# Decoder layer: mixture of experts, cross-attention and quantised feed-forward

A Trainium2 kernel in raw Bass, and a series of changes to it. Each change is traced through the code, then its result is given.

After the expert phase, cross-attention runs over 8 pairs of token tiles and a quantised feed-forward over 16 tiles. The helper `steps` overlaps three stages, with `s1`, `s2` and `s3` working on neighbouring pairs or tiles; two steps stand in front of a two-fold unrolled `Fori` and two behind it. TensorE, VectorE (`dve`), ScalarE (`act`) and GpSimd (`pool`) each run their own queue, with `x_sb` as the residual in SBUF and fixed PSUM banks for matmul results. Every order between queues is a semaphore count. Many dependent `dve` instructions in these two phases are ordered by `Chain`, which counts increments of `attn_chain` or `ffn_chain` and, in `link`, waits for the count issued so far.

## The inputs

The reference program's inputs, by name, type and shape:

~~~text
x: float32 [16, 128, 256]
ctx_2048: float32 [16, 128, 256]
L0_attn_Wg: float32 [8, 256, 256]
L0_attn_Wd: float32 [8, 128, 256]
L0_attn_Ng: float32 [8, 256]
L0_attn_Nd: float32 [8, 128]
L0_attn_sWg: float32 [256, 256]
L0_attn_sWd: float32 [128, 256]
L0_attn_sNg: float32 [256]
L0_attn_sNd: float32 [128]
L0_attn_gate_norm_w: float32 [256]
L0_attn_W_gate: float32 [256, 8]
L0_attn_W_shared_gate: float32 [256, 1]
L0_xattn_theta_w: float32 [64, 128]
L0_xattn_theta_b: float32 [64]
L0_xattn_phi_w: float32 [64, 128]
L0_xattn_phi_b: float32 [64]
L0_xattn_g_w: float32 [64, 128]
L0_xattn_g_b: float32 [64]
L0_xattn_ln_gamma: float32 [64, 256]
L0_xattn_ln_beta: float32 [64, 256]
L0_xattn_out_w: float32 [128, 64]
L0_xattn_out_b: float32 [128]
L0_ffn_w1: float32 [1024, 256]
L0_ffn_w2: float32 [1024, 256]
L0_ffn_w3: float32 [256, 1024]
~~~

## The kernel

This version passes the check below. Parts that the changes do not touch are left out, as marked.

~~~python
from contextlib import ExitStack
import concourse.bass as bass
from concourse import mybir
ALU = mybir.AluOpType
ACT = mybir.ActivationFunctionType
AX = mybir.AxisListType
F32 = mybir.dt.float32
BF16 = mybir.dt.bfloat16
I32 = mybir.dt.int32
P = 128
MAGIC = 12582912.0
LN_EPS = 1e-5
BIT_EPS = 1e-8
RMS_EPS = 1e-6
LEAST = 1e-5
LEVELS = 127.0
def decoder_layer(
    nc: bass.Bass, x, ctx_in, Wg, Wd, Ng, Nd, sWg, sWd, sNg, sNd, gnw, W_gate, W_sgate,
    theta_wT, theta_b, phi_wT, phi_b, g_wT, g_b, gamma, beta, out_wT, out_b, w1T, w2T, w3T, out,
):
    NT, S, H = x.shape
    assert S == P and H == 2 * P
    T = NT * P
    E = W_gate.shape[1]
    I = sWd.shape[0]
    L = theta_wT.shape[1]
    F = w1T.shape[1]
    CAP = min(int(1.5 * I), T // E)
    ND = 16
    DH = CAP // ND
    SLOTS = E * CAP
    ST = SLOTS // P
    Q = E * DH
    RT = P // ND
    ROW = H + 4
    KH = H // P
    G = 4
    SG = NT // G
    XG = ST // G
    HALF = F // 2
    FK = F // P
    assert CAP % ND == 0 and P % ND == 0 and SLOTS % P == 0 and Q <= P and I == P and 2 * L == P and HALF == 512
    rows_dram = nc.dram_tensor("centred_rows", (T, ROW), F32, kind="Internal").ap()
    y_dram = nc.dram_tensor("expert_rows", (SLOTS, H), F32, kind="Internal").ap()
    C_WG, C_WD, C_SG, C_SD, C_W = 0, E, 2 * E, 2 * E + 1, 2 * E + 2
    NCOL = 2 * E + 5
    with ExitStack() as stack:
        def sb(name, shape, dt=F32):
            return stack.enter_context(nc.sbuf_tensor(name, shape, dt))
        def sem(name):
            return stack.enter_context(nc.semaphore(name))
        bank = [stack.enter_context(nc.psum_tensor(f"bank{i}", [P, 512], F32)) for i in range(8)]
        class Region:
            def __init__(self, name, floats):
                self.whole, self.at, self.size = sb(name, [P, floats]), 0, floats
# ... lines 56 to 234 left out
        (a_x, a_mv, a_var, a_rstd, a_nmr, a_xln, a_theta, a_thsb, a_phi, a_phsb, a_g, a_gsb, a_s, a_max, a_exp,
         a_rinv, a_pn, a_pT, a_pTsb, a_tx, a_st, a_stps, a_stsb, a_tvar, a_trstd, a_h1, a_h2, a_h3, a_wo, a_res,
         a_xout) = (
            sem("a_" + n) for n in (
                "x", "mv", "var", "rstd", "nmr", "xln", "theta", "thsb", "phi", "phsb", "g", "gsb", "s", "max",
                "exp", "rinv", "pn", "pT", "pTsb", "tx", "st", "stps", "stsb", "tvar", "trstd", "h1", "h2", "h3",
                "wo", "res", "xout"))
        attn_chain = sem("attn_chain")
        (f_var, f_c, f_f1, f_a, f_qm, f_t1, f_qT, f_up, f_sg, f_h, f_sq, f_amax, f_v, f_r, f_f2, f_hm, f_t3, f_hT,
         f_down, f_o) = (
            sem("f_" + n) for n in (
                "var", "c", "f1", "a", "qm", "t1", "qT", "up", "sg", "h", "sq", "amax", "v", "r", "f2", "hm", "t3",
                "hT", "down", "o"))
        ffn_chain = sem("ffn_chain")
        out_done = [sem("out_even"), sem("out_odd")]
        groups = [("shared", g) for g in range(SG)] + [("expert", g) for g in range(XG)]
        NGR = len(groups)
        def experts_of(tile):
            found = []
            for e in range(E):
                lo, hi = max(e * CAP, tile * P), min((e + 1) * CAP, (tile + 1) * P)
                if lo < hi:
                    found.append((e, lo - tile * P, hi - tile * P))
            return found
        NP = NT // 2
        class Chain:
            def __init__(self, eng, semaphore, per):
                self.eng, self.sem, self.per, self.base, self.k, self.fixed = eng, semaphore, per, 0, 0, 0
            def start(self, base=None):
                self.base, self.k = (self.fixed if base is None else base), 0
            def end(self, counted=True):
                if counted:
                    self.fixed += self.k
            def mark(self, ins):
                self.k += 1
                ins.then_inc(self.sem, 1)
            def pause(self):
                self.k += 1
                self.eng.sem_inc(self.sem, 1)
            def link(self, ins):
                self.mark(ins)
                self.eng.wait_ge(self.sem, self.base + self.k)
        def steps(eng, step, n, chain=None):
            if chain:
                chain.start()
            step(-1, 1, True, False, False)
            step(0, 0, True, True, False)
            if chain:
                chain.end()
            with eng.Fori(0, (n - 2) // 2) as i:
                for u in range(2):
                    if chain:
                        chain.start(chain.fixed + chain.per * (2 * i + u))
                    step(2 * i + 1 + u, (1 + u) % 2, True, True, True)
                    assert not chain or chain.k == chain.per, chain.k
            if chain:
                chain.fixed += chain.per * (n - 2)
                chain.start()
            step(n - 1, (n - 1) % 2, False, True, True)
            step(n, n % 2, False, False, True)
        AW = 7 + 3 + 6
        def ctx_count(p, q):
            return (p + 2) * 8 if q == 0 else (p + 3) * 8
        def out_free(eng, j, q):
            if isinstance(j, int):
                if j >= 2:
                    eng.wait_ge(out_done[q], 16 * (j // 2))
            else:
                eng.wait_ge(out_done[q], (j - q) * 8)
        def free(eng, semaphore, value):
            if not isinstance(value, int) or value > 0:
                eng.wait_ge(semaphore, value)
        block = stack.enter_context(nc.Block())
        @block.sync
        def _(sp):
# ... lines 310 to 313 left out
            sp.dma_start(gate_raw[:, :, E:E + 1], W_sgate.rearrange("(k p) e -> p k e", p=P),
                         allow_slow_non_contiguous=True).then_inc(gate_in, 16)
            sp.dma_start(gnw_sb[:, :], gnw.rearrange("(k p) -> p k", p=P), allow_slow_non_contiguous=True).then_inc(gate_in, 16)
            sp.dma_start(swg_f[:, :, :], sWg.rearrange("(k p) n -> p k n", p=P)).then_inc(sw_in, 16)
            sp.dma_start(swd_f[:, :], sWd).then_inc(sw_in, 16)
# ... lines 319 to 336 left out
            for src, a in ((theta_b, 0), (phi_b, 1), (g_b, 2)):
                for half in range(2):
                    sp.dma_start(abias[half * L:half * L + L, a:a + 1], src.rearrange("(p a) -> p a", a=1))\
                        .then_inc(aw_in, 16)
            sp.dma_start(abias[:, 3:4], out_b.rearrange("(p a) -> p a", a=1)).then_inc(aw_in, 16)
            for dst, src in ((theta_w, theta_wT), (phi_w, phi_wT), (g_w, g_wT)):
                sp.dma_start(dst[:, :], src).then_inc(aw_in, 16)
            sp.wait_ge(e_dn, NGR)
            sp.wait_ge(e_out, G * NGR)
            sp.wait_ge(e_hT, NGR)
            sp.wait_ge(y_out, 16 * XG)
            for half in range(2):
                rows_of = slice(half * L, half * L + L)
                sp.dma_start(out_w[rows_of, :], out_wT).then_inc(aw_in, 16)
                sp.dma_start(gamma_sb[rows_of, :], gamma).then_inc(aw_in, 16)
                sp.dma_start(beta_sb[rows_of, :], beta).then_inc(aw_in, 16)
            def load_ctx(p, q):
                free(sp, a_theta, p - 1)
                free(sp, a_res, p - 1)
                sp.dma_start(ctx_sb[:, q, :, :], ctx_in[bass.ds(p * 2, 2)].rearrange("b p h -> p b h"))\
                    .then_inc(ctx_here[q], 16)
# ... lines 358 to 362 left out
            def store(j, q):
                sp.wait_ge(f_o, j + 1)
                sp.dma_start(out[bass.ds(j, 1)].rearrange("b p h -> p (b h)"), fo[:, q, :]).then_inc(out_done[q], 16)
# ... lines 366 to 370 left out
        NSEG = sum(len(experts_of(t)) for t in range(ST))
        @block.gpsimd
        def _(pool):
            chained = [0]
            def link(ins):
                chained[0] += 1
                ins.then_inc(pool_chain, 1)
                pool.wait_ge(pool_chain, chained[0])
            link(nc.gpsimd.memset(ident[:, :], 0.0))
            nc.gpsimd.affine_select(out=ident[:, :], in_=ident[:, :], compare_op=ALU.not_equal, fill=1.0, base=0,
# ... lines 381 to 384 left out
            kw = dict(allow_small_or_imprecise_dtypes=True)
            nc.gpsimd.iota(digit[:, :], [[1, ND]], base=0, channel_multiplier=0, **kw).then_inc(const_pool, 1)
            nc.gpsimd.iota(token_id[:, :], [[P, NT]], base=0, channel_multiplier=1, **kw).then_inc(const_pool, 1)
            nc.gpsimd.iota(slot_base[:, :, :], [[CAP, E], [0, NT]], base=-1, channel_multiplier=0,
                           **kw).then_inc(const_pool, 1)
            nc.gpsimd.iota(first_score[:, :, :], [[-1, E], [0, NT]], base=E, channel_multiplier=0,
                           **kw).then_inc(const_pool, 1)
            nc.gpsimd.memset(minus_half[:, :], -0.5).then_inc(const_pool, 1)
            pool.wait_ge(varg_done, 3)
            pool.wait_ge(const_pool, 7)
            nc.gpsimd.tensor_tensor(tsc[:, :, :], varg[:, :, :], minus_half[:, :].rearrange("p (a j) -> p a j", a=3),
                                    ALU.pow).then_inc(tsc_done, 1)
            pool.wait_ge(rows_out, 16)
            pool.wait_ge(slot_ready, 1)
            for tile in range(ST):
                nc.gpsimd.indirect_dma_start(
                    xg[:, tile, :], None, rows_dram,
                    bass.IndirectOffsetOnAxis(ap=slot_tok[:, tile:tile + 1], axis=0)).then_inc(xg_in[tile // G], 16)
            for n in range(NGR):
                pool.wait_ge(e_v, n + 1)
                nc.gpsimd.tensor_tensor(m2[:, n % 2, 2, :], m2[:, n % 2, 1, :], minus_half[:, 0:G],
                                        ALU.pow).then_inc(e_r, 1)
            pool.wait_ge(y_out, 16 * XG)
            pool.wait_ge(choice_ready, 2)
            def gather(p):
                for j in (2 * p, 2 * p + 1):
                    for k in range(2):
                        nc.gpsimd.indirect_dma_start(
                            yg[:, k, j, :], None, y_dram,
                            bass.IndirectOffsetOnAxis(ap=tok_slot[:, k, j:j + 1], axis=0)).then_inc(yg_in[p], 16)
            gather(0)
            gather(1)
            pool.wait_ge(yg_in[0], 64)
            pool.sem_inc(y_here, 1)
            for p in range(-1, NP + 1):
                if p >= 1:
                    pool.wait_ge(a_tvar, p)
                    nc.gpsimd.tensor_tensor(tst[:, 13:14], tst[:, 12:13], minus_half[:, 0:1],
                                            ALU.pow).then_inc(a_trstd, 1)
                if p + 1 < NP:
                    pool.wait_ge(a_var, p + 2)
                    nc.gpsimd.tensor_tensor(bvar[:, (p + 1) % 2, :, 1], bvar[:, (p + 1) % 2, :, 0],
                                            minus_half[:, 0:2], ALU.pow).then_inc(a_rstd, 1)
                    pool.wait_ge(ctx_here[(p + 1) % 2], 16 * ((p + 1) // 2 + 1))
                    pool.wait_ge(a_xln, p + 2)
                    xp = x_sb[:, 2 * p + 2:2 * p + 4, :]
                    nc.gpsimd.tensor_tensor(xp, xp, ctx_sb[:, (p + 1) % 2], ALU.add).then_inc(a_res, 1)
                if p + 2 < NP:
                    pool.wait_ge(yg_in[p + 2], 64)
                    pool.sem_inc(y_here, 1)
                if p + 3 < NP:
                    gather(p + 3)
            def step(j, q, s1, s2, s3):
                if s1:
                    pool.wait_ge(f_var, j + 2)
                    nc.gpsimd.tensor_tensor(fx[:, 1 - q, 1:2], fx[:, 1 - q, 0:1], minus_half[:, 0:1],
                                            ALU.pow).then_inc(f_c, 1)
                if s2:
                    pool.wait_ge(f_v, j + 1)
                    nc.gpsimd.tensor_tensor(fu[:, q, 4:5], fu[:, q, 3:4], minus_half[:, 0:1],
                                            ALU.pow).then_inc(f_r, 1)
            steps(pool, step, NT)
        @block.vector
        def _(dve):
            chained = [0]
            def link(ins):
                chained[0] += 1
                ins.then_inc(dve_chain, 1)
                dve.wait_ge(dve_chain, chained[0])
# ... lines 454 to 492 left out
            def by_e(ap):
                return ap.unsqueeze(1).to_broadcast([P, E, NT])
# ... lines 495 to 567 left out
            nc.vector.tensor_reduce(tok_w[:, :, :], choice[:, 2:4, :, :].rearrange("p k e j -> p k j e"), AX.X,
                                    ALU.add).then_inc(choice_ready, 1)
            nc.vector.tensor_copy(tok_slot[:, :, :], tok_slot_f[:, :, :]).then_inc(choice_ready, 1)
            dve.wait_ge(sig_exp, 1)
            link(nc.vector.tensor_scalar(sig[:, 2, :], sig[:, 1, :], 1.0, None, ALU.add))
            link(nc.vector.reciprocal(sig[:, 0, :], sig[:, 2, :]))
            def weight_scales(ps, a, b):
                link(nc.vector.tensor_tensor(wmean[:, a:b], ps[:, 0:b - a], inv_count[:, a:b], ALU.mult))
                link(nc.vector.tensor_scalar(wmean[:, a:b], wmean[:, a:b], LEAST, None, ALU.max))
                nc.vector.tensor_scalar(wthr[:, 0, a:b], wmean[:, a:b], 0.5, None, ALU.mult).then_inc(dve_chain, 1)
                chained[0] += 1
                link(nc.vector.tensor_scalar(wthr[:, 1, a:b], wmean[:, a:b], -0.5, None, ALU.mult))
            quantised = [0]
            def quantise(dst, src, col, n):
                m = quantised[0]
                below = w_below[:, m % 2, 0:n]
                if m >= 2:
                    dve.wait_ge(wq_done, m - 1)
                link(nc.vector.tensor_scalar(below, src, wthr[:, 1, col:col + 1], None, ALU.is_lt))
                nc.vector.scalar_tensor_tensor(out=dst, in0=src, scalar=wthr[:, 0, col:col + 1],
                                               in1=below, op0=ALU.is_gt,
                                               op1=ALU.subtract).then_inc(wq_done, 1)
                quantised[0] += 1
# ... lines 591 to 635 left out
            def group_mid(n):
# ... lines 637 to 647 left out
                nc.vector.tensor_reduce(u[:, 3, :], hn[:, b], AX.X, ALU.max,
                                        apply_absolute_value=True).then_inc(dve_chain, 1)
                chained[0] += 1
                dve.wait_ge(e_sq, G * (n + 1))
# ... lines 652 to 675 left out
            def group_out(n):
                kind, g = groups[n]
                dve.wait_ge(e_dn, n + 1)
                for t in range(G):
                    src = bank[2 + t // 2][:, (t % 2) * H:(t % 2 + 1) * H]
                    if kind == "shared":
                        xt = x_sb[:, g * G + t, :]
                        nc.vector.scalar_tensor_tensor(out=xt, in0=src, scalar=m2[:, n % 2, 8, t:t + 1], in1=xt,
                                                       op0=ALU.mult, op1=ALU.add).then_inc(e_out, 1)
                    else:
                        nc.vector.tensor_scalar(xn[:, n % 2, t, :], src, m2[:, n % 2, 8, t:t + 1], None,
                                                ALU.mult).then_inc(e_out, 1)
# ... lines 688 to 697 left out
                group_out(n)
            dve.wait_ge(fwtot_ps, 1)
            weight_scales(bank[7], C_W, NCOL)
            dve.wait_ge(rows_out, 16)
            for i in range(3):
                for a in range(0, KH * F, 1024):
                    quantise(w_q[:, i, a:a + 1024], w_f[:, i, a:a + 1024], C_W + i, 1024)
            link(nc.vector.memset(block_mean[:, :], 0.0))
            for half in range(2):
                nc.vector.memset(block_mean[half * L:half * L + L, half * L:half * L + L], 1.0 / L)\
                    .then_inc(const_dve, 1)
            dve.wait_ge(choice_ready, 2)
            chain = Chain(dve, attn_chain, 11)
            def step(p, q, s1, s2, s3):
                link = chain.link
                if s3:
                    dve.wait_ge(a_tx, p)
                    link(nc.vector.bn_stats(tst[:, 0:6], bank[6][:, 0:H]))
                    chain.pause()
                    link(nc.vector.bn_aggr(tst[:, 6:8], tst[:, 0:6]))
                    free(dve, a_stps, p - 1)
                    link(nc.vector.tensor_scalar(tst[:, 8:9], tst[:, 6:7], abias[:, 2:3], None, ALU.add))
                    nc.vector.scalar_tensor_tensor(out=tst[:, 9:10], in0=tst[:, 8:9], scalar=tst[:, 8:9],
                                                   in1=tst[:, 7:8], op0=ALU.mult, op1=ALU.add).then_inc(a_st, 1)
                if s2:
                    for b in range(2):
                        dve.wait_ge(a_s, 2 * p + 1 + b)
                        free(dve, a_exp, 4 * p)
                        nc.vector.tensor_reduce(nmax[:, b, :], bank[2 + b][:, :].rearrange("p (c s) -> p c s", c=KH),
                                                AX.X, ALU.max, negate=True).then_inc(a_max, 1)
                if s3:
                    dve.wait_ge(a_stps, p)
                    link(nc.vector.tensor_copy(tst[:, 10:12], bank[1][:, H:H + 2]))
                    chain.mark(nc.vector.tensor_scalar(tst[:, 14:15], tst[:, 10:11], abias[:, 2:3], None,
                                                       ALU.subtract))
                    link(nc.vector.tensor_tensor(tst[:, 15:16], tst[:, 10:11], tst[:, 10:11], ALU.mult))
                    nc.vector.scalar_tensor_tensor(out=tst[:, 12:13], in0=tst[:, 11:12], scalar=LN_EPS,
                                                   in1=tst[:, 15:16], op0=ALU.add,
                                                   op1=ALU.subtract).then_inc(a_tvar, 1)
                    nc.vector.scalar_tensor_tensor(out=h1_sb[:, :], in0=bank[6][:, 0:H], scalar=tst[:, 14:15],
                                                   in1=gamma_sb[:, :], op0=ALU.subtract,
                                                   op1=ALU.mult).then_inc(a_h1, 1)
                if s1:
                    r = 1 - q
                    dve.wait_ge(y_here, p + 2)
                    for k in range(2):
                        for b in range(2):
                            j = (p + 1) * 2 + b
                            xt = x_sb[:, bass.ds(j, 1), :].rearrange("p a h -> p (a h)")
                            nc.vector.scalar_tensor_tensor(
                                out=xt, in0=yg[:, k, bass.ds(j, 1), :].rearrange("p a h -> p (a h)"),
                                scalar=tok_w[:, k, bass.ds(j, 1)], in1=xt, op0=ALU.mult,
                                op1=ALU.add).then_inc(a_x, 1)
                        if k == 0:
                            dve.wait_ge(a_x, 4 * p + 6)
                    dve.wait_ge(a_x, 4 * p + 8)
                    chain.pause()
                    for b in range(2):
                        xt = x_sb[:, bass.ds((p + 1) * 2 + b, 1), :].rearrange("p a h -> p (a h)")
                        chain.mark(nc.vector.bn_stats(bst[:, r, b, :], xt))
                    dve.wait_ge(attn_chain, chain.base + chain.k)
                    chain.pause()
                    for b in range(2):
                        nc.vector.bn_aggr(bmv[:, r, b, :], bst[:, r, b, :]).then_inc(a_mv, 1)
                    dve.wait_ge(a_mv, 2 * p + 4)
                    nc.vector.tensor_scalar(bvar[:, r, :, 0], bmv[:, r, :, 1], LN_EPS, None,
                                            ALU.add).then_inc(a_var, 1)
                if s3:
                    dve.wait_ge(a_trstd, p)
                    dve.wait_ge(a_h1, p)
                    free(dve, a_h3, p - 1)
                    nc.vector.scalar_tensor_tensor(out=h2_sb[:, :], in0=h1_sb[:, :], scalar=tst[:, 13:14],
                                                   in1=beta_sb[:, :], op0=ALU.mult, op1=ALU.add).then_inc(a_h2, 1)
                if s2:
# ... lines 772 to 774 left out
                    for b in range(2):
                        dve.wait_ge(a_rinv, 2 * p + 1 + b)
                        free(dve, a_pT, 2 * p - 1 + b)
                        for c in range(KH):
                            nc.vector.tensor_scalar(pn_sb[:, b, c, :], p_sb[:, b, c, :], rinv[:, b, c:c + 1], None,
                                                    ALU.mult).then_inc(a_pn, 1)
                if s1:
                    dve.wait_ge(a_rstd, p + 2)
                    nc.vector.scalar_tensor_tensor(out=bvar[:, r, :, 2], in0=bmv[:, r, :, 0], scalar=-1.0,
                                                   in1=bvar[:, r, :, 1], op0=ALU.mult,
                                                   op1=ALU.mult).then_inc(a_nmr, 1)
                if s3:
                    dve.wait_ge(a_wo, 2 * p)
                    dve.wait_ge(a_res, p)
                    xp = x_sb[:, bass.ds((p - 1) * 2, 2), :].rearrange("p b h -> p (b h)")
                    nc.vector.scalar_tensor_tensor(out=xp, in0=bank[7][:, :], scalar=abias[:, 3:4], in1=xp,
                                                   op0=ALU.add, op1=ALU.add).then_inc(a_xout, 1)
            dve.wait_ge(aw_in, 16 * AW)
            steps(dve, step, NP, chain)
            chain = Chain(dve, ffn_chain, 14)
            def step(j, q, s1, s2, s3):
                link = chain.link
                if s3:
                    r, u = 1 - q, fu[:, 1 - q, :]
                    dve.wait_ge(f_r, j)
                    link(nc.vector.tensor_scalar(u[:, 5:6], u[:, 4:5], fx[:, r, 6:7], None, ALU.mult))
                    link(nc.vector.tensor_scalar(u[:, 6:7], u[:, 1:2], u[:, 5:6], LEAST, ALU.mult, ALU.max))
                    link(nc.vector.reciprocal(u[:, 7:8], u[:, 6:7]))
                    nc.vector.tensor_scalar(u[:, 8:9], u[:, 7:8], LEVELS, u[:, 5:6], ALU.mult,
                                            ALU.mult).then_inc(f_f2, 1)
                    chain.mark(nc.vector.tensor_scalar(u[:, 9:10], u[:, 6:7], 1.0 / LEVELS,
                                                       wmean[:, C_W + 2:C_W + 3], ALU.mult, ALU.mult))
                if s1:
                    r = 1 - q
                    xt = x_sb[:, bass.ds(j + 1, 1), :].rearrange("p a h -> p (a h)")
                    link(nc.vector.bn_stats(fst[:, r, :], xt))
                    chain.pause()
                    link(nc.vector.bn_aggr(fmv[:, r, :], fst[:, r, :]))
                    nc.vector.tensor_scalar(fx[:, r, 0:1], fmv[:, r, 1:2], 1.0 + RMS_EPS, LN_EPS * RMS_EPS, ALU.mult,
                                            ALU.add).then_inc(f_var, 1)
                    free(dve, f_qm, j)
                    link(nc.vector.tensor_scalar(fxc[:, r, :], xt, fmv[:, r, 0:1], None, ALU.subtract))
                    link(nc.vector.tensor_reduce(fx[:, r, 2:3], fxc[:, r, :], AX.X, ALU.max,
                                                 apply_absolute_value=True))
                if s2:
                    for i in range(2):
                        dve.wait_ge(f_sg, 2 * j + 1 + i)
                        if i == 0:
                            free(dve, f_hm, j - 1)
                        nc.vector.tensor_tensor(fh[:, q, i * HALF:(i + 1) * HALF], bank[2 * i + 1][:, :],
                                                fsg[:, i, :], ALU.mult).then_inc(f_h, 1)
                if s1:
# ... lines 827 to 835 left out
                    link(nc.vector.tensor_scalar(fx[:, r, 6:7], fx[:, r, 3:4], 1.0 / LEVELS,
                                                 wmean[:, C_W + 1:C_W + 2], ALU.mult, ALU.mult))
                    chain.mark(nc.vector.tensor_tensor(fx[:, r, 8:9], fx[:, r, 6:7], fx[:, r, 6:7], ALU.mult))
                if s2:
                    u = fu[:, q, :]
                    dve.wait_ge(f_h, 2 * j + 2)
                    nc.vector.tensor_reduce(u[:, 1:2], fh[:, q, :], AX.X, ALU.max,
                                            apply_absolute_value=True).then_inc(f_amax, 1)
                    dve.wait_ge(f_sq, j + 1)
                    link(nc.vector.tensor_scalar(u[:, 2:3], u[:, 0:1], fx[:, q, 8:9], None, ALU.mult))
                    nc.vector.tensor_scalar(u[:, 3:4], u[:, 2:3], 1.0 / F, RMS_EPS, ALU.mult,
                                            ALU.add).then_inc(f_v, 1)
                if s3:
                    r = 1 - q
                    dve.wait_ge(ffn_chain, chain.base + chain.k)
                    dve.wait_ge(f_down, j)
                    xt = x_sb[:, bass.ds(j - 1, 1), :].rearrange("p a h -> p (a h)")
                    out_free(dve, j - 1, r)
                    nc.vector.scalar_tensor_tensor(out=fo[:, r, :], in0=bank[7][:, 0:H], scalar=fu[:, r, 9:10],
                                                   in1=xt, op0=ALU.mult, op1=ALU.add).then_inc(f_o, 1)
            dve.wait_ge(a_xout, NP)
            steps(dve, step, NT, chain)
        @block.scalar
        def _(act):
            def abs_sum(src, col, n):
                nc.scalar.activation(abs_out[:, 0:n], src, ACT.Abs, accum_out=wsum[:, col:col + 1])\
                    .then_inc(wsum_done, 1)
                act.wait_ge(wsum_done, abs_sum.n + 1)
                abs_sum.n += 1
# ... lines 865 to 884 left out
            def group_scale(n):
                act.wait_ge(e_f1, 2 * n + 1)
                if n >= 2:
                    act.wait_ge(e_tps, n - 1)
                for t in range(G):
                    nc.scalar.activation(qm[:, n % 2, t, :], xn[:, n % 2, t, :], ACT.Identity, bias=magic[:, 0:1],
                                         scale=m1[:, n % 2, 4, t:t + 1]).then_inc(e_qm, 1)
# ... lines 892 to 932 left out
            nc.scalar.activation(tst_act[:, 0:1], magic[:, 0:1], ACT.Exp, scale=0.0).then_inc(act_chain, 1)
            act.wait_ge(aw_in, 16 * AW)
            def step(p, q, s1, s2, s3):
                r = 1 - q
                if s2:
                    for b in range(2):
                        dve_max = 2 * p + 1 + b
                        act.wait_ge(a_max, dve_max)
                        free(act, a_pn, 4 * p)
                        for c in range(KH):
                            nc.scalar.activation(p_sb[:, b, c, :], bank[2 + b][:, c * H:(c + 1) * H], ACT.Exp,
                                                 bias=nmax[:, b, c:c + 1],
                                                 accum_out=rsum[:, b, c:c + 1]).then_inc(a_exp, 1)
                if s1:
                    act.wait_ge(a_theta, p + 2)
                    free(act, a_s, 2 * p)
                    nc.scalar.activation(th_sb[:, r, :], bank[0][:, 0:H], ACT.Identity,
                                         bias=abias[:, 0:1]).then_inc(a_thsb, 1)
                if s1:
                    act.wait_ge(a_nmr, p + 2)
                    free(act, a_g, p)
                    for b in range(2):
                        xt = x_sb[:, bass.ds((p + 1) * 2 + b, 1), :].rearrange("p a h -> p (a h)")
                        ins = nc.scalar.activation(xln[:, r, b, :], xt, ACT.Identity, bias=bvar[:, r, b, 2:3],
                                                   scale=bvar[:, r, b, 1:2])
                    ins.then_inc(a_xln, 1)
                if s2:
                    for b in range(2):
                        act.wait_ge(a_pT, 2 * p + 1 + b)
                        free(act, a_tx, p)
                        nc.scalar.activation(pT_sb[:, b].rearrange("p c t -> p (c t)"), bank[4 + b][:, :],
                                             ACT.Copy).then_inc(a_pTsb, 1)
                if s3:
                    act.wait_ge(a_h2, p)
                    free(act, a_wo, 2 * (p - 1))
                    nc.scalar.activation(h3_sb[:, :], h2_sb[:, :], ACT.Relu).then_inc(a_h3, 1)
                if s1:
                    act.wait_ge(a_phi, p + 2)
                    nc.scalar.activation(ph_sb[:, r, :], bank[0][:, H:2 * H], ACT.Identity,
                                         bias=abias[:, 1:2]).then_inc(a_phsb, 1)
                    act.wait_ge(a_g, p + 2)
                    free(act, a_tx, p)
                    nc.scalar.activation(g_sb[:, r].rearrange("p b c l -> p (b c l)"), bank[1][:, 0:H],
                                         ACT.Copy).then_inc(a_gsb, 1)
            steps(act, step, NP)
            nc.scalar.activation(tst_act[:, 1:2], magic[:, 0:1], ACT.Silu, scale=0.0).then_inc(act_chain, 1)
            def step(j, q, s1, s2, s3):
                r = 1 - q
                if s3:
                    act.wait_ge(f_f2, j)
                    free(act, f_t3, j - 1)
                    nc.scalar.activation(fhm[:, :], fh[:, r, :], ACT.Identity, bias=magic[:, 0:1],
                                         scale=fu[:, r, 8:9]).then_inc(f_hm, 1)
                if s2:
                    act.wait_ge(f_a, j + 1)
                    for i in range(2):
                        act.wait_ge(f_up, 2 * j + 1 + i)
                        free(act, f_h, 2 * j - 1 + i)
                        nc.scalar.activation(fsg[:, i, :], bank[2 * i][:, :], ACT.Silu,
                                             scale=fx[:, q, 5:6]).then_inc(f_sg, 1)
                if s1:
                    act.wait_ge(f_f1, j + 2)
                    free(act, f_t1, j)
                    nc.scalar.activation(fqm[:, r, :], fxc[:, r, :], ACT.Identity, bias=magic[:, 0:1],
                                         scale=fx[:, r, 7:8]).then_inc(f_qm, 1)
                if s3:
                    act.wait_ge(f_t3, j)
                    free(act, f_down, j - 1)
                    for i in range(2):
                        nc.scalar.activation(fhT[:, i * HALF:(i + 1) * HALF], bank[5 + i][:, :], ACT.Identity,
                                             bias=magic[:, 1:2]).then_inc(f_hT, 1)
                if s2:
                    act.wait_ge(f_h, 2 * j + 2)
                    free(act, f_v, j - 1)
                    nc.scalar.activation(fsq[:, q, :], fh[:, q, :], ACT.Square,
                                         accum_out=fu[:, q, 0:1]).then_inc(f_sq, 1)
                if s1:
                    act.wait_ge(f_t1, j + 2)
                    free(act, f_up, 2 * j)
                    nc.scalar.activation(fqT[:, r].rearrange("p k t -> p (k t)"), bank[4][:, 0:H], ACT.Identity,
                                         bias=magic[:, 1:2]).then_inc(f_qT, 1)
            steps(act, step, NT)
        @block.tensor
        def _(pe):
# ... lines 1017 to 1040 left out
            nc.tensor.matmul(bank[3][:, 0:E * NT], after_bf[:, :], mask[:, :, :].rearrange("p e j -> p (e j)"),
                             start=False, stop=True).then_inc(count_ps, 1)
            pe.wait_ge(onehot_ready, 2)
            for j in range(NT):
# ... lines 1045 to 1050 left out
            nc.tensor.matmul(bank[5][:, 0:ST], spread[:, :, :].rearrange("q r d -> q (r d)"), own_tile[:, :],
                             start=True, stop=True).then_inc(slot_ps, 1)
            pe.wait_ge(wsum_done, C_W)
            nc.tensor.matmul(bank[6][:, 0:C_W], ones[:, :], wsum[:, 0:C_W], start=True, stop=True)\
# ... lines 1055 to 1110 left out
            pe.wait_ge(const_dve, 16)
            pe.wait_ge(aw_in, 16 * AW)
            def step(p, q, s1, s2, s3):
                r = 1 - q
                if s2:
# ... lines 1116 to 1118 left out
                    for b in range(2):
                        half = slice(b * L, b * L + L)
                        for c in range(KH):
                            last = nc.tensor.matmul(bank[2 + b][:, c * H:(c + 1) * H],
                                                    th_sb[half, q, c * P:(c + 1) * P], ph_sb[half, q, :],
                                                    start=True, stop=True)
                        last.then_inc(a_s, 1)
                if s3:
                    pe.wait_ge(a_st, p)
                    if s2:
                        pe.wait_ge(a_gsb, p + 1)
                    nc.tensor.matmul(bank[1][:, H:H + 2], block_mean[:, :], tst[:, 8:10], start=True,
                                     stop=True).then_inc(a_stps, 1)
                if s1:
                    if isinstance(p, int):
# ... lines 1134 to 1137 left out
                    for b in range(2):
                        last = nc.tensor.matmul(bank[0][b * L:b * L + L, 0:H], theta_w[:, :], ctx_sb[:, r, b, :],
                                                start=True, stop=True)
                    last.then_inc(a_theta, 1)
                if s2:
                    for b in range(2):
                        pe.wait_ge(a_pn, 4 * p + 2 * b + 2)
                        free(pe, a_pTsb, 2 * p - 1 + b)
                        for c in range(KH):
                            for d in range(KH):
                                last = nc.tensor.transpose(bank[4 + b][:, d * H + c * P:d * H + (c + 1) * P],
                                                           pn_sb[:, b, c, d * P:(d + 1) * P], ident[:, :])
                        last.then_inc(a_pT, 1)
                if s3:
                    pe.wait_ge(a_h3, p)
                    free(pe, a_xout, p - 1)
                    for b in range(2):
                        half = slice(b * L, b * L + L)
                        if b == 1:
                            pe.wait_ge(a_wo, 2 * p - 1)
                        nc.tensor.matmul(bank[7][:, b * H:(b + 1) * H], out_w[half, :], h3_sb[half, :],
                                         start=True, stop=True).then_inc(a_wo, 1)
                if s1:
                    pe.wait_ge(a_xln, p + 2)
                    pe.wait_ge(a_thsb, p + 2)
                    for b in range(2):
                        last = nc.tensor.matmul(bank[0][b * L:b * L + L, H:2 * H], phi_w[:, :], xln[:, r, b, :],
                                                start=True, stop=True)
                    last.then_inc(a_phi, 1)
                    free(pe, a_tvar, p)
                    if s2:
                        pe.wait_ge(a_gsb, p + 1)
                    for b in range(2):
                        for c in range(KH):
                            at = (b * KH + c) * L
                            last = nc.tensor.matmul(bank[1][:, at:at + L], xln[:, r, b, c * P:(c + 1) * P],
                                                    g_w[:, :], start=True, stop=True)
                    last.then_inc(a_g, 1)
                if s2:
# ... lines 1177 to 1179 left out
                    for b in range(2):
                        for d in range(KH):
                            last = nc.tensor.matmul(bank[6][b * L:b * L + L, 0:H], g_sb[:, q, b, d, :],
                                                    pT_sb[:, b, d, :], start=(d == 0), stop=(d == KH - 1))
                    last.then_inc(a_tx, 1)
            steps(pe, step, NP)
            def step(j, q, s1, s2, s3):
                r = 1 - q
                if s2:
                    pe.wait_ge(f_qT, j + 1)
                    for i in range(2):
                        free(pe, f_h, 2 * j - 1 + i)
                        for u in range(2):
                            for k in range(KH):
                                last = nc.tensor.matmul(bank[2 * i + u][:, :], fqT[:, q, k, :],
                                                        up_q[u][:, k, i * HALF:(i + 1) * HALF], start=(k == 0),
                                                        stop=(k == KH - 1))
                        last.then_inc(f_up, 1)
                if s3:
                    pe.wait_ge(f_hm, j)
                    free(pe, f_hT, 2 * (j - 1))
                    for k in range(FK):
                        last = nc.tensor.transpose(bank[5 + k // 4][:, (k % 4) * P:(k % 4 + 1) * P],
                                                   fhm[:, k * P:(k + 1) * P], ident[:, :])
                    last.then_inc(f_t3, 1)
                if s1:
                    pe.wait_ge(f_qm, j + 2)
                    free(pe, f_qT, j + 1)
                    for k in range(KH):
                        last = nc.tensor.transpose(bank[4][:, k * P:(k + 1) * P], fqm[:, r, k * P:(k + 1) * P],
                                                   ident[:, :])
                    last.then_inc(f_t1, 1)
                if s3:
                    pe.wait_ge(f_hT, 2 * j)
                    free(pe, f_o, j - 1)
                    for k in range(FK):
                        last = nc.tensor.matmul(bank[7][:, 0:H], fhT[:, k * P:(k + 1) * P], down_q[:, k, :],
                                                start=(k == 0), stop=(k == FK - 1))
                    last.then_inc(f_down, 1)
            steps(pe, step, NT)
_INS = ['x', 'ctx_2048', 'L0_attn_Wg', 'L0_attn_Wd', 'L0_attn_Ng', 'L0_attn_Nd', 'L0_attn_sWg', 'L0_attn_sWd',
# ... lines 1221 to 1224 left out
_TRANSPOSED = {'L0_xattn_theta_w', 'L0_xattn_phi_w', 'L0_xattn_g_w', 'L0_xattn_out_w', 'L0_ffn_w1', 'L0_ffn_w2',
               'L0_ffn_w3'}
_OUTS = [((16, 128, 256), 'float32')]
def kernel(**inputs):
# ... lines 1229 to 1234 left out
    for name in _INS:
# ... lines 1236 to 1238 left out
        args.append(nc.dram_tensor(f"in_{name}_dram", a.shape, _mybir.dt.from_np(a.dtype), kind="ExternalInput").ap())
    for i, (shape, dtype) in enumerate(_OUTS):
        dt = _mybir.dt.from_np(_np.dtype(dtype))
        args.append(nc.dram_tensor(f"out_{i}_dram", shape, dt, kind="ExternalOutput").ap())
# ... lines 1243 to 1247 left out
~~~

## The check

Each version is built for the chip and then run in the instruction-level simulator with its race detector on. The run must end, and the outputs must be finite and agree with the reference within bounds. A version can fail by a data race (a PSUM bank conflict among them), a semaphore race, a deadlock, NaN or inf, wrong values, a read of memory that it has not written, or a refusal by the build. The simulator fills memory that was never written with NaN and refuses most reads of bytes that still belong to an earlier tile.

## Change 1, to the kernel above

~~~diff
--- before.py
+++ after.py
@@ -268,9 +268,6 @@
             def mark(self, ins):
                 self.k += 1
                 ins.then_inc(self.sem, 1)
-            def pause(self):
-                self.k += 1
-                self.eng.sem_inc(self.sem, 1)
             def link(self, ins):
                 self.mark(ins)
                 self.eng.wait_ge(self.sem, self.base + self.k)
@@ -707,13 +704,13 @@
                 nc.vector.memset(block_mean[half * L:half * L + L, half * L:half * L + L], 1.0 / L)\
                     .then_inc(const_dve, 1)
             dve.wait_ge(choice_ready, 2)
-            chain = Chain(dve, attn_chain, 11)
+            chain = Chain(dve, attn_chain, 8)
             def step(p, q, s1, s2, s3):
                 link = chain.link
                 if s3:
                     dve.wait_ge(a_tx, p)
                     link(nc.vector.bn_stats(tst[:, 0:6], bank[6][:, 0:H]))
-                    chain.pause()
+                    dve.wait_ge(aw_in, 16 * AW)
                     link(nc.vector.bn_aggr(tst[:, 6:8], tst[:, 0:6]))
                     free(dve, a_stps, p - 1)
                     link(nc.vector.tensor_scalar(tst[:, 8:9], tst[:, 6:7], abias[:, 2:3], None, ALU.add))
@@ -750,13 +747,13 @@
                                 op1=ALU.add).then_inc(a_x, 1)
                         if k == 0:
                             dve.wait_ge(a_x, 4 * p + 6)
-                    dve.wait_ge(a_x, 4 * p + 8)
-                    chain.pause()
-                    for b in range(2):
+                    for b in range(2):
+                        dve.wait_ge(a_x, 4 * p + 7 + b)
+                        dve.wait_ge(choice_ready, 2)
                         xt = x_sb[:, bass.ds((p + 1) * 2 + b, 1), :].rearrange("p a h -> p (a h)")
                         chain.mark(nc.vector.bn_stats(bst[:, r, b, :], xt))
                     dve.wait_ge(attn_chain, chain.base + chain.k)
-                    chain.pause()
+                    dve.wait_ge(choice_ready, 2)
                     for b in range(2):
                         nc.vector.bn_aggr(bmv[:, r, b, :], bst[:, r, b, :]).then_inc(a_mv, 1)
                     dve.wait_ge(a_mv, 2 * p + 4)
@@ -791,7 +788,7 @@
                                                    op0=ALU.add, op1=ALU.add).then_inc(a_xout, 1)
             dve.wait_ge(aw_in, 16 * AW)
             steps(dve, step, NP, chain)
-            chain = Chain(dve, ffn_chain, 14)
+            chain = Chain(dve, ffn_chain, 13)
             def step(j, q, s1, s2, s3):
                 link = chain.link
                 if s3:
@@ -808,7 +805,7 @@
                     r = 1 - q
                     xt = x_sb[:, bass.ds(j + 1, 1), :].rearrange("p a h -> p (a h)")
                     link(nc.vector.bn_stats(fst[:, r, :], xt))
-                    chain.pause()
+                    dve.wait_ge(a_xout, NP)
                     link(nc.vector.bn_aggr(fmv[:, r, :], fst[:, r, :]))
                     nc.vector.tensor_scalar(fx[:, r, 0:1], fmv[:, r, 1:2], 1.0 + RMS_EPS, LN_EPS * RMS_EPS, ALU.mult,
                                             ALU.add).then_inc(f_var, 1)
~~~

The change deletes `Chain.pause`, puts waits on `aw_in`, `choice_ready` and `a_xout` where it was called, gives each `bn_stats` into `bst` its own `a_x` wait, and lowers the chains' `per` to 8 and 13. Two things are to be checked: whether `per` equals the increments of `attn_chain` and `ffn_chain` in each full step, and whether `4 * p + 7 + b` covers both additions into that tile of `x_sb`.

In a full pair step `dve` marks `attn_chain` at `bn_stats`, `bn_aggr` and the write of `tst[:, 8:9]`, then at `tensor_copy`, `tst[:, 14:15]` and `tst[:, 15:16]`, then at two `bn_stats` into `bst`: eight increments. The kernel above counted 11 with three calls of `pause`, and its assert on `chain.per` holds, so the lines left out add none. The feed-forward step counted 14 with one `pause`; 13 remain. A wait for `base + k` therefore still means that every increment issued so far has arrived, and `bn_aggr` follows its `bn_stats`. The waits put in for `pause` were all met before the `steps` call they stand in, so they cannot block.

Step p starts with `a_x` at `4 * p + 4`. The `k == 0` additions bring `4 * p + 6`, which is awaited. The `k == 1` additions follow, tile b = 0 first. The Trainium skill's PSUM page calls VectorE's queue strict FIFO, so `4 * p + 7` counts the second addition into tile 0 and `4 * p + 8` the one into tile 1. Each `bn_stats` reads a finished tile.

Verdict: it passes the check.

Result: the version passed the check.

## Change 2, on top of change 1

~~~diff
--- before.py
+++ after.py
@@ -749,11 +749,9 @@
                             dve.wait_ge(a_x, 4 * p + 6)
                     for b in range(2):
                         dve.wait_ge(a_x, 4 * p + 7 + b)
-                        dve.wait_ge(choice_ready, 2)
                         xt = x_sb[:, bass.ds((p + 1) * 2 + b, 1), :].rearrange("p a h -> p (a h)")
                         chain.mark(nc.vector.bn_stats(bst[:, r, b, :], xt))
                     dve.wait_ge(attn_chain, chain.base + chain.k)
-                    dve.wait_ge(choice_ready, 2)
                     for b in range(2):
                         nc.vector.bn_aggr(bmv[:, r, b, :], bst[:, r, b, :]).then_inc(a_mv, 1)
                     dve.wait_ge(a_mv, 2 * p + 4)
@@ -781,7 +779,7 @@
                                                    in1=bvar[:, r, :, 1], op0=ALU.mult,
                                                    op1=ALU.mult).then_inc(a_nmr, 1)
                 if s3:
-                    dve.wait_ge(a_wo, 2 * p)
+                    dve.wait_ge(a_wo, p)
                     dve.wait_ge(a_res, p)
                     xp = x_sb[:, bass.ds((p - 1) * 2, 2), :].rearrange("p b h -> p (b h)")
                     nc.vector.scalar_tensor_tensor(out=xp, in0=bank[7][:, :], scalar=abias[:, 3:4], in1=xp,
@@ -805,7 +803,6 @@
                     r = 1 - q
                     xt = x_sb[:, bass.ds(j + 1, 1), :].rearrange("p a h -> p (a h)")
                     link(nc.vector.bn_stats(fst[:, r, :], xt))
-                    dve.wait_ge(a_xout, NP)
                     link(nc.vector.bn_aggr(fmv[:, r, :], fst[:, r, :]))
                     nc.vector.tensor_scalar(fx[:, r, 0:1], fmv[:, r, 1:2], 1.0 + RMS_EPS, LN_EPS * RMS_EPS, ALU.mult,
                                             ALU.add).then_inc(f_var, 1)
@@ -844,7 +841,6 @@
                                             ALU.add).then_inc(f_v, 1)
                 if s3:
                     r = 1 - q
-                    dve.wait_ge(ffn_chain, chain.base + chain.k)
                     dve.wait_ge(f_down, j)
                     xt = x_sb[:, bass.ds(j - 1, 1), :].rearrange("p a h -> p (a h)")
                     out_free(dve, j - 1, r)
@@ -961,7 +957,7 @@
                                              ACT.Copy).then_inc(a_pTsb, 1)
                 if s3:
                     act.wait_ge(a_h2, p)
-                    free(act, a_wo, 2 * (p - 1))
+                    free(act, a_wo, p - 1)
                     nc.scalar.activation(h3_sb[:, :], h2_sb[:, :], ACT.Relu).then_inc(a_h3, 1)
                 if s1:
                     act.wait_ge(a_phi, p + 2)
@@ -1150,10 +1146,9 @@
                     free(pe, a_xout, p - 1)
                     for b in range(2):
                         half = slice(b * L, b * L + L)
-                        if b == 1:
-                            pe.wait_ge(a_wo, 2 * p - 1)
-                        nc.tensor.matmul(bank[7][:, b * H:(b + 1) * H], out_w[half, :], h3_sb[half, :],
-                                         start=True, stop=True).then_inc(a_wo, 1)
+                        last = nc.tensor.matmul(bank[7][:, b * H:(b + 1) * H], out_w[half, :], h3_sb[half, :],
+                                                start=True, stop=True)
+                    last.then_inc(a_wo, 1)
                 if s1:
                     pe.wait_ge(a_xln, p + 2)
                     pe.wait_ge(a_thsb, p + 2)
~~~

The change signals `a_wo` once per pair instead of twice, drops the wait between the two matmuls, rescales its waiters, and removes waits on `choice_ready`, `a_xout` and `ffn_chain` from the `dve` steps. Two things are to be checked: whether the two matmuls into `bank[7]` are safe with no wait between them, and whether `fu[:, r, 9:10]` has landed before the write of `fo` reads it in every step.

The two matmuls of a pair take `out_w[half, :]` and `h3_sb[half, :]`, with `half` covering partitions 0 to 63 for b = 0 and 64 to 127 for b = 1. They are different row tiles of the array. Both write all 128 partitions of `bank[7]`, columns 0 to 255 and 256 to 511 of one 2 KiB bank. The version it starts from put `pe.wait_ge(a_wo, 2 * p - 1)` between them; now nothing stands there. The Trainium skill's TensorE page says that such tiles run concurrently, and its PSUM page that two writes from different row tiles into one bank and quadrant collide. The new `a_wo` counts agree with their waiters, but order only what follows the second matmul. The first pair collides in `bank[7]`.

`fu[:, r, 9:10]` is marked on `ffn_chain`, and a later `link` waits past the mark while `s1` or `s2` is true. In the last feed-forward step both are false, so the write of `fo` is unordered. That second fault comes later, because those steps start behind `dve.wait_ge(a_xout, NP)`.

Verdict: it fails with a data race.

Result: the version failed with a data race.

~~~text
PsumBankConflict: PSUM bank conflict (core 0): PE WRITE(bank7) and the earlier PE WRITE(bank7) both use PSUM bank 7, partitions 0-31, and nothing orders them: the earlier instruction is PE instruction #377 and engine PE is only synchronized with PE instructions through #376. PSUM collision: two Tensor Engine matmuls from different row tiles (stationary operands at SBUF partitions 0 and 64, tiling mode 64x128) write the same PSUM bank quadrant (partitions 0-127 and 0-127) without ordering. The PE array runs different row tiles of one tiling mode concurrently; on trn2 this is NRT error 1004 (PSUM_COLLISION) at 4 or more fp32 columns per matmul and silently wrong sums at 1-2 columns. Order the two with a semaphore wait, or put them on different banks. (neuron-cc's scheduler fences such pairs, in a pass concourse does not run; Tile serializes the accesses to each PSUM bank.)
[cut]
~~~

## Change 3, on top of change 1

~~~diff
--- before.py
+++ after.py
@@ -805,7 +805,6 @@
                     r = 1 - q
                     xt = x_sb[:, bass.ds(j + 1, 1), :].rearrange("p a h -> p (a h)")
                     link(nc.vector.bn_stats(fst[:, r, :], xt))
-                    dve.wait_ge(a_xout, NP)
                     link(nc.vector.bn_aggr(fmv[:, r, :], fst[:, r, :]))
                     nc.vector.tensor_scalar(fx[:, r, 0:1], fmv[:, r, 1:2], 1.0 + RMS_EPS, LN_EPS * RMS_EPS, ALU.mult,
                                             ALU.add).then_inc(f_var, 1)
@@ -844,7 +843,6 @@
                                             ALU.add).then_inc(f_v, 1)
                 if s3:
                     r = 1 - q
-                    dve.wait_ge(ffn_chain, chain.base + chain.k)
                     dve.wait_ge(f_down, j)
                     xt = x_sb[:, bass.ds(j - 1, 1), :].rearrange("p a h -> p (a h)")
                     out_free(dve, j - 1, r)
~~~

The change removes two waits from the feed-forward step on `dve`: the one on `a_xout` between `bn_stats` and `bn_aggr`, and the one on `ffn_chain` before the write of `fo`. Two things are to be checked: whether `fu[:, r, 9:10]` has landed before that write reads it in every step that `steps` emits, and whether `bn_aggr` is still ordered after the `bn_stats` that fills `fst`.

`chain.mark` signals `ffn_chain` for `u[:, 9:10]` and waits for nothing. In a full step the next instruction is `link(nc.vector.bn_stats(fst[:, r, :], xt))`, which waits for five increments past `base`, the mark being the fourth. In step n - 1 the `link` on `u[:, 2:3]` waits past it too. In step n, with j = 16, `s1` and `s2` are false: after the mark come only `f_down`, `out_free` and the write of `fo`, which reads `fu[:, r, 9:10]`.

`f_down` at 16 goes back through `f_hT`, `f_t3` and `f_hm` to `f_f2`, which the instruction in front of the mark raises; `out_free` counts stores of odd tiles up to tile 13. Neither covers the mark, so the last `fo` reads a scalar with no semaphore behind it. On the chip the path from `f_f2` to `f_down` would most likely outlast a one-column write; what is broken is the check's rule that a wait or an explicit drain order two such `dve` instructions.

`bn_aggr` stands behind the wait inside `link(nc.vector.bn_stats(...))`, and `a_xout` was awaited before `steps`. That place holds.

Verdict: it fails with a data race.

Result: the version failed with a data race.

~~~text
RaceCondition: Single-core race (core 0)
READ(work_region) without proper synchronization with prior op WRITE(work_region) which is DVE instruction #954, but this READ is only synchronized with DVE instructions through #953.
Prior Instruction I-1857 : DVE TensorScalarPtr out=[dt.float32@work_region_set+12545:[[18176, 128], [1, 1]]] in=[dt.float32@work_region_set+12542:[[18176, 128], [1, 1]], 0.007874015748031496, dt.float32@wmean_set+20:[[21, 128], [1, 1]]] op0=AluOpType.mult reverse0=False op1=AluOpType.mult reverse1=False apply_transpose=False is_tensor_scalar_addr=False is_scalar_tensor_tensor=False is_tensor_tensor_scan=False negate_second_output=False  update:S[ffn_chain]++1
[cut]
~~~

## Change 4, on top of change 1

~~~diff
--- before.py
+++ after.py
@@ -710,7 +710,6 @@
                 if s3:
                     dve.wait_ge(a_tx, p)
                     link(nc.vector.bn_stats(tst[:, 0:6], bank[6][:, 0:H]))
-                    dve.wait_ge(aw_in, 16 * AW)
                     link(nc.vector.bn_aggr(tst[:, 6:8], tst[:, 0:6]))
                     free(dve, a_stps, p - 1)
                     link(nc.vector.tensor_scalar(tst[:, 8:9], tst[:, 6:7], abias[:, 2:3], None, ALU.add))
@@ -749,11 +748,9 @@
                             dve.wait_ge(a_x, 4 * p + 6)
                     for b in range(2):
                         dve.wait_ge(a_x, 4 * p + 7 + b)
-                        dve.wait_ge(choice_ready, 2)
                         xt = x_sb[:, bass.ds((p + 1) * 2 + b, 1), :].rearrange("p a h -> p (a h)")
                         chain.mark(nc.vector.bn_stats(bst[:, r, b, :], xt))
                     dve.wait_ge(attn_chain, chain.base + chain.k)
-                    dve.wait_ge(choice_ready, 2)
                     for b in range(2):
                         nc.vector.bn_aggr(bmv[:, r, b, :], bst[:, r, b, :]).then_inc(a_mv, 1)
                     dve.wait_ge(a_mv, 2 * p + 4)
@@ -805,7 +802,6 @@
                     r = 1 - q
                     xt = x_sb[:, bass.ds(j + 1, 1), :].rearrange("p a h -> p (a h)")
                     link(nc.vector.bn_stats(fst[:, r, :], xt))
-                    dve.wait_ge(a_xout, NP)
                     link(nc.vector.bn_aggr(fmv[:, r, :], fst[:, r, :]))
                     nc.vector.tensor_scalar(fx[:, r, 0:1], fmv[:, r, 1:2], 1.0 + RMS_EPS, LN_EPS * RMS_EPS, ALU.mult,
                                             ALU.add).then_inc(f_var, 1)
~~~

The change removes the waits on `aw_in`, `choice_ready` and `a_xout` that stand before `bn_stats` and `bn_aggr` in the two `dve` steps. Two things are to be checked: whether the remaining `attn_chain`, `ffn_chain` and `a_x` waits order each of these instructions after the writes it reads, and whether the build accepts `bn_stats` and `bn_aggr` directly behind waits whose values come from the loop index.

In the pair step `link(nc.vector.bn_stats(tst[:, 0:6], bank[6][:, 0:H]))` waits for its own mark, so `bn_aggr` behind it reads landed data. For `bst`, each `bn_stats` waits for `a_x` at `4 * p + 7 + b`, the second addition into its tile, and `dve.wait_ge(attn_chain, chain.base + chain.k)` in a full step asks for all 8 increments before the `bn_aggr` loop. In the feed-forward step `link` does the same for `fst`, and `x_sb` was settled by `dve.wait_ge(a_xout, NP)` in front of `steps`. The removed values of `aw_in`, `choice_ready` and `a_xout` were all awaited before their loops, so those waits ordered nothing new. Waits are not counted in `k`, so `per` stays 8 and 13.

The kernel above already issues `bn_stats` directly behind `dve.wait_ge(a_tx, p)`, where p comes from the loop index. `wait_ge` is a call of its own and takes no operand of the instruction that follows. `bn_aggr` has the same form, one input and one output, and stands behind the same kind of wait.

Verdict: it passes the check.

Result: the version passed the check.

## Change 5, on top of change 4

~~~diff
--- before.py
+++ after.py
@@ -751,6 +751,7 @@
                         xt = x_sb[:, bass.ds((p + 1) * 2 + b, 1), :].rearrange("p a h -> p (a h)")
                         chain.mark(nc.vector.bn_stats(bst[:, r, b, :], xt))
                     dve.wait_ge(attn_chain, chain.base + chain.k)
+                    dve.wait_ge(choice_ready, 2)
                     for b in range(2):
                         nc.vector.bn_aggr(bmv[:, r, b, :], bst[:, r, b, :]).then_inc(a_mv, 1)
                     dve.wait_ge(a_mv, 2 * p + 4)
@@ -840,7 +841,6 @@
                                             ALU.add).then_inc(f_v, 1)
                 if s3:
                     r = 1 - q
-                    dve.wait_ge(ffn_chain, chain.base + chain.k)
                     dve.wait_ge(f_down, j)
                     xt = x_sb[:, bass.ds(j - 1, 1), :].rearrange("p a h -> p (a h)")
                     out_free(dve, j - 1, r)
~~~

The change puts a wait on `choice_ready` back before the pair step's `bn_aggr` loop and removes the wait on `ffn_chain` before the write of `fo`. Two things are to be checked: whether both `bn_stats` results in `bst` have landed when the `bn_aggr` loop reads them, and whether `fu[:, r, 9:10]` has landed when the write of `fo` reads it in every step that `steps` emits.

The two `bn_stats` into `bst` are marked on `attn_chain`, and `dve.wait_ge(attn_chain, chain.base + chain.k)` follows them. `k` is 8 there in a full step and 2 in `step(-1, 1, True, False, False)`, in each case every increment issued. Both results have landed before the `bn_aggr` loop. `choice_ready` at 2 was awaited before the chain was made, so the added wait passes at once and is not counted in `k`.

`fu[:, r, 9:10]` is written under `chain.mark`, fourth on `ffn_chain` in a step with `s3`. With `s1` true, the `link` on `bn_stats` waits for the fifth; in step 15 the `link` on `u[:, 2:3]` does. Step 16 has `s3` only. Its waits after the mark are `f_down` at 16 and, in `out_free`, `out_done[1]` at 112. The first follows from `f_f2`, raised one instruction before the mark; the second counts earlier stores.

So the final write of `fo` reads its scalar with no semaphore after the instruction that writes it. The chip would most likely have finished that one column before `f_down`; the check asks for a wait or an explicit drain between these two `dve` instructions.

Verdict: it fails with a data race.

Result: the version failed with a data race.

~~~text
RaceCondition: Single-core race (core 0)
READ(work_region) without proper synchronization with prior op WRITE(work_region) which is DVE instruction #954, but this READ is only synchronized with DVE instructions through #953.
Prior Instruction I-1845 : DVE TensorScalarPtr out=[dt.float32@work_region_set+12545:[[18176, 128], [1, 1]]] in=[dt.float32@work_region_set+12542:[[18176, 128], [1, 1]], 0.007874015748031496, dt.float32@wmean_set+20:[[21, 128], [1, 1]]] op0=AluOpType.mult reverse0=False op1=AluOpType.mult reverse1=False apply_transpose=False is_tensor_scalar_addr=False is_scalar_tensor_tensor=False is_tensor_tensor_scan=False negate_second_output=False  update:S[ffn_chain]++1
[cut]
~~~
